# A change to a kernel

A Trainium2 kernel in raw Bass for eight cores. Each change is traced through the code before it is run; then its result is given, and at the end why.

## The reference

~~~python
import numpy as np
import jax
import jax.numpy as jnp
def _softmax(x, axis=-1):
    return jax.nn.softmax(x, axis=axis)
def _gelu(x):
    return jax.nn.gelu(x, approximate=True)
def _silu(x):
    return jax.nn.silu(x)
def _sigmoid(x):
    return jax.nn.sigmoid(x)
def _layernorm(x, axis=-1, eps=1e-5):
    m = jnp.mean(x, axis=axis, keepdims=True)
    v = jnp.var(x, axis=axis, keepdims=True)
    return (x - m) / jnp.sqrt(v + eps)
def _scatter_add(tgt, idx, src, axis=0):
    return tgt.at[idx].add(src)
def _segment_sum(src, seg, n):
    return jax.ops.segment_sum(src, seg, n)
kernel_name = 'mk_seq_preln_d1_jaxref_4096_51372c'
def setup_inputs(seed: int = 0):
    np.random.seed(seed)
    _w = jnp.asarray
    def _L0_attn_setup():
        import jax, jax.numpy as jnp
        import numpy as np
        B, C, L = (64, 512, 4096)
        key = jax.random.key(seed)
        x = jax.random.normal(key, (B, C, L), dtype=jnp.float32)
        return {'x': x}
    _L0_attn_in = _L0_attn_setup()
    def _L0_ffn_setup():
        import jax, jax.numpy as jnp
        import numpy as np
        B, S, DIN, DOUT = (4, 2048, 4096, 4096)
        key = jax.random.key(seed)
        k1, k2, k3 = jax.random.split(key, 3)
        x = jax.random.normal(k1, (B, S, DIN), dtype=jnp.float32)
        bound_w = 1.0 / np.sqrt(DIN)
        weight = jax.random.uniform(k2, (DOUT, DIN), minval=-bound_w, maxval=bound_w, dtype=jnp.float32)
        bias = jax.random.uniform(k3, (DOUT,), minval=-bound_w, maxval=bound_w, dtype=jnp.float32)
        kk = jnp.asarray(1.0, dtype=jnp.float32)
        aa = jnp.asarray(1.0, dtype=jnp.float32)
        return {'x': x, 'weight': weight, 'bias': bias, 'kk': kk, 'aa': aa}
    _L0_ffn_in = _L0_ffn_setup()
    _d = {
        "L0_attn_x": _L0_attn_in["x"],
        "L0_ffn_weight": _L0_ffn_in["weight"],
        "L0_ffn_bias": _L0_ffn_in["bias"],
        "L0_ffn_kk": _L0_ffn_in["kk"],
        "L0_ffn_aa": _L0_ffn_in["aa"],
    }
    _x0 = _d["L0_attn_x"]
    _d["L0_attn_x"] = jax.random.normal(jax.random.fold_in(jax.random.key(seed), 1), (1, 8192, 4096), dtype=_x0.dtype)
    del _x0
    return _d
def reference(L0_attn_x, L0_ffn_weight, L0_ffn_bias, L0_ffn_kk, L0_ffn_aa):
    def _L0_attn_ref(x):
        import jax, jax.numpy as jnp
        import numpy as np
        B, C, L = (64, 512, 4096)
        b, c, l = x.shape
        q = jnp.transpose(x, (2, 0, 1))
        scale = jnp.asarray(c, x.dtype) ** 0.5
        scores = jnp.einsum('lnc,lmc->lnm', q, q) / scale
        prob = jax.nn.softmax(scores, axis=-1)
        msg = jnp.einsum('lnm,lmc->lnc', prob, q)
        return x + jnp.transpose(msg, (1, 2, 0))
    def _L0_ffn_ref(x, weight, bias, kk, aa):
        import jax, jax.numpy as jnp
        import numpy as np
        B, S, DIN, DOUT = (4, 2048, 4096, 4096)
        w_b = aa * jnp.tanh(kk * weight)
        y = jnp.einsum('bsi,oi->bso', x, w_b)
        return y + bias
    x = L0_attn_x
    x = x + _L0_attn_ref(_layernorm(x, axis=-1))
    x = x + _L0_ffn_ref(_layernorm(x, axis=-1), L0_ffn_weight, L0_ffn_bias, L0_ffn_kk, L0_ffn_aa)
    return x
~~~

## The kernel

This version passes the check below.

~~~python
import contextlib
import numpy as np
import ml_dtypes
import concourse.bass as bass
import concourse.mybir as mybir
from concourse.bass_utils import run_bass_kernel_spmd
F32 = mybir.dt.float32
BF16 = mybir.dt.bfloat16
AF = mybir.ActivationFunctionType
ALU = mybir.AluOpType
EPS = 1e-5
NCORES = 8
D = 4096
TOK = 1024
NT = TOK // 128
NOT_ = D // 512
IC = D // 128
NW = 16
WPC = (IC * 512) // NW
NWS = 5
NTO = 16
_NC_CACHE = {}
def build_nc():
    nc = bass.Bass("TRN2", target_bir_lowering=False)
    x_h = nc.dram_tensor("x", [TOK, D], F32, kind="ExternalInput")
    w_h = nc.dram_tensor("w2d", [NOT_ * 128, IC * 512], F32, kind="ExternalInput")
    br_h = nc.dram_tensor("biasrow", [1, D], F32, kind="ExternalInput")
    kk_h = nc.dram_tensor("kk", [128, 1], F32, kind="ExternalInput")
    aa_h = nc.dram_tensor("aa", [128, 1], F32, kind="ExternalInput")
    id_h = nc.dram_tensor("ident", [128, 128], BF16, kind="ExternalInput")
    y_h = nc.dram_tensor("y", [TOK, D], F32, kind="ExternalOutput")
    es = contextlib.ExitStack()
    sb = nc.sbuf_tensor
    h2T = es.enter_context(sb("h2T", [128, NT * D], BF16))
    wp = [es.enter_context(sb(f"wp{i}", [128, IC * 512], BF16)) for i in range(2)]
    xs = [es.enter_context(sb(f"xs{i}", [128, D], F32)) for i in range(2)]
    h2b = es.enter_context(sb("h2b", [128, D], BF16))
    wr = es.enter_context(sb("wring", [128, NWS * WPC], F32))
    kk = es.enter_context(sb("kk_sb", [128, 1], F32))
    aa = es.enter_context(sb("aa_sb", [128, 1], F32))
    ident = es.enter_context(sb("ident_sb", [128, 128], BF16))
    stats = es.enter_context(sb("stats", [128, 96], F32))
    mv = es.enter_context(sb("mv", [128, 2], F32))
    sc = es.enter_context(sb("sc", [128, 8], F32))
    s1a = es.enter_context(sb("s1a", [128, NT], F32))
    b1a = es.enter_context(sb("b1a", [128, NT], F32))
    rbb = [es.enter_context(sb(f"rb{i}", [128, 512], F32)) for i in range(4)]
    outs = [es.enter_context(sb(f"outs{i}", [128, 512], F32)) for i in range(4)]
    ps_acc = [es.enter_context(nc.psum_tensor(f"ps_acc{i}", [128, 512], F32)) for i in range(4)]
    ps_tr = [es.enter_context(nc.psum_tensor(f"ps_tr{i}", [128, 512], F32)) for i in range(2)]
    ps_wu = es.enter_context(nc.psum_tensor("ps_wu", [128, 512], F32))
    sem = nc.semaphore
    s_const = es.enter_context(sem("s_const"))
    s_xin = [es.enter_context(sem(f"s_xin{i}")) for i in range(2)]
    s_rb = [es.enter_context(sem(f"s_rb{i}")) for i in range(4)]
    s_ywr = [es.enter_context(sem(f"s_ywr{i}")) for i in range(4)]
    s_wl = [es.enter_context(sem(f"s_wl{i}")) for i in range(NWS)]
    s_ba = [es.enter_context(sem(f"s_ba{i}")) for i in range(4)]
    s_bb = [es.enter_context(sem(f"s_bb{i}")) for i in range(4)]
    s_v = es.enter_context(sem("s_v"))
    s_sc = es.enter_context(sem("s_sc"))
    s_evT = es.enter_context(sem("s_evT"))
    s_evTo = es.enter_context(sem("s_evTo"))
    s_trT = es.enter_context(sem("s_trT"))
    s_wp = es.enter_context(sem("s_wp"))
    s_grp = es.enter_context(sem("s_grp"))
    s_ev = es.enter_context(sem("s_ev"))
    block = es.enter_context(nc.Block())
    GROUPS = [(ot, t) for ot in range(NOT_) for t in range(NT)]
    NG = len(GROUPS)
    last_g_of_ot = {ot: max(g for g, (o, _) in enumerate(GROUPS) if o == ot)
                    for ot in range(NOT_)}
    evac_after_tile = {t: [] for t in range(NT)}
    late_evacs = []
    prev_tile = 0
    for g, (ot, t) in enumerate(GROUPS[:8]):
        at = max(t + 2, prev_tile)
        if at <= NT - 1:
            evac_after_tile[at].append(g)
            prev_tile = at
        else:
            late_evacs.append(g)
    late_evacs += [g for g in range(8, NG)]
    @block.sync
    def _(sync):
        sync.dma_start(kk[:, :], kk_h[:, :]).then_inc(s_const, 16)
        sync.dma_start(aa[:, :], aa_h[:, :]).then_inc(s_const, 16)
        sync.dma_start(ident[:, :], id_h[:, :]).then_inc(s_const, 16)
        sync.dma_start(xs[0][:, :], x_h[0:128, :]).then_inc(s_xin[0], 16)
        sync.dma_start(xs[1][:, :], x_h[128:256, :]).then_inc(s_xin[1], 16)
        def load_x(t):
            sync.wait_ge(s_sc, 3 * (t - 2) + 3)
            sync.wait_ge(s_v, 4 * (t - 2) + 4)
            sync.dma_start(xs[t % 2][:, :], x_h[t * 128:(t + 1) * 128, :]).then_inc(s_xin[t % 2], 16)
        def rb(g):
            ot, t = GROUPS[g]
            sync.dma_start(rbb[g % 4][:, :],
                           x_h[t * 128:(t + 1) * 128, ot * 512:(ot + 1) * 512]).then_inc(s_rb[g % 4], 16)
        def finish(og):
            oot, ott = GROUPS[og]
            sync.wait_ge(s_ba[og % 4], 16 * (og // 4 + 1))
            sync.dma_start(y_h[ott * 128:(ott + 1) * 128, oot * 512:(oot + 1) * 512],
                           outs[og % 4][:, :]).then_inc(s_ywr[og % 4], 16)
        for g in range(4):
            rb(g)
        load_x(2)
        load_x(3)
        for g in range(4, NG):
            if g <= 7:
                load_x(g)
            sync.wait_ge(s_ev, g - 3)
            finish(g - 4)
            rb(g)
            if g >= NG - 2:
                sync.wait_ge(s_ev, g - 1)
                finish(g - 2)
        for og in range(NG - 2, NG):
            sync.wait_ge(s_ev, og + 1)
            finish(og)
        for i in range(4):
            sync.wait_ge(s_ywr[i], 16 * (NG // 4))
    @block.vector
    def _(vector):
        def emit_evac(g):
            ot, t = GROUPS[g]
            vector.wait_ge(s_grp, g + 1)
            vector.wait_ge(s_rb[g % 4], 16 * (g // 4 + 1))
            if g >= 4:
                vector.wait_ge(s_ywr[g % 4], 16 * ((g - 4) // 4 + 1))
            vector.scalar_tensor_tensor(outs[g % 4][:, :], rbb[g % 4][:, :],
                                        s1a[:, t:t + 1], ps_acc[g % 4][:, :],
                                        ALU.mult, ALU.add)
            vector.drain()
            vector.tensor_scalar(outs[g % 4][:, :], outs[g % 4][:, :],
                                 b1a[:, t:t + 1], None, ALU.add).then_inc(s_ev, 1)
        vector.wait_ge(s_const, 48)
        for t in range(NT):
            p = t % 2
            vector.wait_ge(s_xin[p], 16 * (t // 2 + 1))
            for j in range(8):
                vector.bn_stats(stats[:, 48 * p + 6 * j:48 * p + 6 * j + 6],
                                xs[p][:, 512 * j:512 * (j + 1)])
            vector.drain()
            vector.bn_aggr(mv[:, 0:2], stats[:, 48 * p:48 * p + 48])
            vector.drain()
            vector.tensor_scalar(sc[:, 1:2], mv[:, 1:2], EPS, None, ALU.add).then_inc(s_v, 1)
            vector.wait_ge(s_sc, 3 * t + 1)
            vector.reciprocal(sc[:, 2:3], sc[:, 0:1])
            vector.drain()
            vector.tensor_scalar(s1a[:, t:t + 1], sc[:, 2:3], 2.0, 1.0, ALU.mult, ALU.add)
            vector.scalar_tensor_tensor(b1a[:, t:t + 1], mv[:, 0:1], -2.0, sc[:, 2:3],
                                        ALU.mult, ALU.mult)
            vector.drain()
            vector.tensor_scalar(sc[:, 3:4], mv[:, 1:2], s1a[:, t:t + 1], s1a[:, t:t + 1],
                                 ALU.mult, ALU.mult)
            vector.reciprocal(sc[:, 4:5], s1a[:, t:t + 1])
            vector.drain()
            vector.tensor_mul(sc[:, 2:3], sc[:, 2:3], sc[:, 4:5])
            vector.tensor_scalar(sc[:, 1:2], sc[:, 3:4], EPS, None, ALU.add)
            vector.drain()
            for _ in range(1):
                vector.tensor_scalar(sc[:, 3:4], sc[:, 2:3], sc[:, 2:3], sc[:, 1:2],
                                     ALU.mult, ALU.mult)
                vector.drain()
                vector.tensor_scalar(sc[:, 3:4], sc[:, 3:4], -0.5, 1.5, ALU.mult, ALU.add)
                vector.drain()
                vector.tensor_mul(sc[:, 2:3], sc[:, 2:3], sc[:, 3:4])
                vector.drain()
            vector.tensor_mul(sc[:, 3:4], sc[:, 2:3], aa[:, :])
            vector.drain()
            vector.tensor_mul(sc[:, 6:7], s1a[:, t:t + 1], sc[:, 3:4])
            vector.scalar_tensor_tensor(sc[:, 7:8], mv[:, 0:1], -1.0, s1a[:, t:t + 1],
                                        ALU.mult, ALU.mult)
            vector.drain()
            vector.tensor_mul(sc[:, 7:8], sc[:, 7:8], sc[:, 3:4]).then_inc(s_v, 1)
            vector.drain()
            vector.tensor_scalar(h2b[:, 0:1024], xs[p][:, 0:1024], sc[:, 6:7],
                                 sc[:, 7:8], ALU.mult, ALU.add).then_inc(s_v, 1)
            vector.tensor_scalar(h2b[:, 1024:2048], xs[p][:, 1024:2048], sc[:, 6:7],
                                 sc[:, 7:8], ALU.mult, ALU.add).then_inc(s_v, 1)
            for k in range(1, 8, 2):
                vector.wait_ge(s_trT, 8 * t + k + 1)
                vector.tensor_copy(h2T[:, t * D + k * 512: t * D + (k + 1) * 512],
                                   ps_tr[1][:, :]).then_inc(s_evTo, 1)
            for g in evac_after_tile[t]:
                emit_evac(g)
        for g in late_evacs:
            emit_evac(g)
    @block.scalar
    def _(scalar):
        wl = [0]
        def issue_w():
            w = wl[0]
            while w < NOT_ * NW and w % NWS >= 3:
                w += 1
            if w >= NOT_ * NW:
                return
            ot, j = divmod(w, NW)
            sl = w % NWS
            scalar.dma_start(wr[:, sl * WPC:(sl + 1) * WPC],
                             w_h[ot * 128:(ot + 1) * 128, j * WPC:(j + 1) * WPC]).then_inc(s_wl[sl], 16)
            wl[0] = w + 1
        def tanh_batch(ot, lo=0, hi=NTO):
            for jop in range(lo, hi):
                w = ot * NW + jop
                sl = w % NWS
                scalar.wait_ge(s_wl[sl], 16 * (w // NWS + 1))
                scalar.activation(wp[ot % 2][:, jop * WPC:(jop + 1) * WPC],
                                  wr[:, sl * WPC:(sl + 1) * WPC],
                                  AF.Tanh, bias=0.0, scale=kk[:, :]).then_inc(s_wp, 1)
                scalar.drain()
                if sl < 3:
                    issue_w()
        def tile_block(t):
            scalar.wait_ge(s_v, 4 * t + 1)
            scalar.activation(sc[:, 0:1], sc[:, 1:2], AF.Sqrt).then_inc(s_sc, 1)
            scalar.drain()
            scalar.wait_ge(s_v, 4 * t + 2)
            if t > 0:
                scalar.wait_ge(s_trT, 8 * t)
            scalar.activation(h2b[:, 2048:3072], xs[t % 2][:, 2048:3072], AF.Identity,
                              bias=sc[:, 7:8], scale=sc[:, 6:7]).then_inc(s_sc, 1)
            scalar.activation(h2b[:, 3072:D], xs[t % 2][:, 3072:D], AF.Identity,
                              bias=sc[:, 7:8], scale=sc[:, 6:7]).then_inc(s_sc, 1)
            for k in range(0, 8, 2):
                scalar.wait_ge(s_trT, 8 * t + k + 1)
                scalar.copy(h2T[:, t * D + k * 512: t * D + (k + 1) * 512],
                            ps_tr[0][:, :]).then_inc(s_evT, 1)
        scalar.wait_ge(s_const, 48)
        scalar.wait_ge(s_xin[0], 16)
        for _ in range(3):
            issue_w()
        tile_block(0)
        tanh_batch(0)
        for t in range(1, NT):
            tile_block(t)
            if 1 <= t <= 4:
                tanh_batch(1, 4 * (t - 1), 4 * t)
        for ot in range(2, NOT_):
            scalar.wait_ge(s_grp, last_g_of_ot[ot - 2] + 1)
            tanh_batch(ot)
    @block.tensor
    def _(tensor):
        tensor.wait_ge(s_const, 48)
        for _ in range(60):
            tensor.matmul(ps_wu[:, 0:128], ident[:, :], ident[:, :], start=True, stop=True)
        for j in range(NWS):
            tensor.wait_ge(s_wl[j], 16)
            for _ in range(3):
                tensor.matmul(ps_wu[:, 0:128], ident[:, :], ident[:, :], start=True, stop=True)
        trg_ctr = [0]
        def emit_tg(t):
            for k in range(8):
                if k == 0:
                    tensor.wait_ge(s_v, 4 * t + 3)
                elif k == 2:
                    tensor.wait_ge(s_v, 4 * t + 4)
                elif k == 4:
                    tensor.wait_ge(s_sc, 3 * t + 2)
                elif k == 6:
                    tensor.wait_ge(s_sc, 3 * t + 3)
                trg = trg_ctr[0]
                if trg >= 2:
                    u = trg - 2
                    tensor.wait_ge(s_evT if u % 2 == 0 else s_evTo, u // 2 + 1)
                for q in range(4):
                    ic = 4 * k + q
                    mm = tensor.matmul(ps_tr[trg % 2][:, q * 128:(q + 1) * 128],
                                       h2b[:, ic * 128:(ic + 1) * 128], ident[:, :],
                                       start=True, stop=True)
                mm.then_inc(s_trT, 1)
                trg_ctr[0] += 1
        emitted_t = set()
        for g, (ot, t) in enumerate(GROUPS):
            first_of_ot = (t <= 1)
            if t not in emitted_t:
                emit_tg(t)
                emitted_t.add(t)
            if not first_of_ot:
                tensor.wait_ge(s_wp, NTO * (ot + 1))
            if ot > 0:
                tensor.wait_ge(s_evT, 4 * (t + 1))
                tensor.wait_ge(s_evTo, 4 * (t + 1))
            if g >= 4:
                tensor.wait_ge(s_ev, g - 3)
            for ic in range(IC):
                if first_of_ot and ic % 8 == 0:
                    tensor.wait_ge(s_wp, NTO * ot + ic // 2 + 4)
                if ot == 0 and ic % 4 == 0:
                    k = ic // 4
                    tensor.wait_ge(s_evT if k % 2 == 0 else s_evTo,
                                   4 * t + k // 2 + 1)
                mm = tensor.matmul(ps_acc[g % 4][:, :],
                                   h2T[:, t * D + ic * 128: t * D + (ic + 1) * 128],
                                   wp[ot % 2][:, ic * 512:(ic + 1) * 512],
                                   start=(ic == 0), stop=(ic == IC - 1))
            mm.then_inc(s_grp, 1)
    @block.gpsimd
    def _(gpsimd):
        gpsimd.wait_ge(s_const, 48)
        gpsimd.wait_ge(s_xin[0], 16)
        def issue_piece(w):
            ot, j = divmod(w, NW)
            sl = w % NWS
            if w >= NWS:
                gpsimd.wait_ge(s_wp, w - NWS + 1)
            gpsimd.dma_start(wr[:, sl * WPC:(sl + 1) * WPC],
                             w_h[ot * 128:(ot + 1) * 128,
                                 j * WPC:(j + 1) * WPC]).then_inc(s_wl[sl], 16)
        def evens(ot):
            for j in range(NW):
                w = ot * NW + j
                if w % NWS >= 3:
                    issue_piece(w)
        evens(0)
        evens(1)
        for g in range(NG):
            ot = g // NT
            if g % NT == 0 and ot + 1 >= 2 and ot + 1 < NOT_:
                evens(ot + 1)
            oot, ott = GROUPS[g]
            gpsimd.wait_ge(s_ev, g + 1)
            gpsimd.dma_start(outs[g % 4][:, :],
                             bass.AP(br_h, oot * 512, [[0, 128], [1, 512]]),
                             accum_op=ALU.add).then_inc(s_ba[g % 4], 16)
    es.close()
    return nc
def kernel(L0_attn_x, L0_ffn_weight, L0_ffn_bias, L0_ffn_kk, L0_ffn_aa):
    x = np.asarray(L0_attn_x, np.float32).reshape(8192, D)
    W = np.asarray(L0_ffn_weight, np.float32)
    bias = np.asarray(L0_ffn_bias, np.float32)
    kk_v = np.float32(np.asarray(L0_ffn_kk))
    aa_v = np.float32(np.asarray(L0_ffn_aa))
    w2d = np.ascontiguousarray(
        W.T.reshape(IC, 128, NOT_, 512).transpose(2, 1, 0, 3).reshape(NOT_ * 128, IC * 512))
    biasrow = np.ascontiguousarray(bias.reshape(1, D))
    kk_b = np.full((128, 1), kk_v, np.float32)
    aa_b = np.full((128, 1), aa_v, np.float32)
    ident = np.eye(128, dtype=ml_dtypes.bfloat16)
    if "nc" not in _NC_CACHE:
        _NC_CACHE["nc"] = build_nc()
    nc = _NC_CACHE["nc"]
    in_maps = []
    for c in range(NCORES):
        in_maps.append({
            "x": x[c * TOK:(c + 1) * TOK, :],
            "w2d": w2d,
            "biasrow": biasrow,
            "kk": kk_b,
            "aa": aa_b,
            "ident": ident,
        })
    res = run_bass_kernel_spmd(nc, in_maps, core_ids=list(range(NCORES)))
    out = np.concatenate([np.asarray(r["y"]) for r in res.results], axis=0)
    return out.reshape(1, 8192, D).astype(np.float32, copy=False)
~~~

## The check

Each version is built for the chip and then run in the instruction-level simulator with its race detector on. The run must end, and the outputs must be finite and agree with the reference within bounds. A version can fail by a data race, a semaphore race, a deadlock, NaN or inf, wrong values, a read of memory that it has not written, or a refusal by the build. The simulator fills memory that was never written with NaN and refuses most reads of bytes that still belong to an earlier tile.

## Change 1, to the kernel above

~~~diff
--- before.py
+++ after.py
@@ -6,6 +6,7 @@
 from concourse.bass_utils import run_bass_kernel_spmd
 F32 = mybir.dt.float32
 BF16 = mybir.dt.bfloat16
+I32 = mybir.dt.int32
 AF = mybir.ActivationFunctionType
 ALU = mybir.AluOpType
 EPS = 1e-5
@@ -13,316 +14,354 @@
 D = 4096
 TOK = 1024
 NT = TOK // 128
-NOT_ = D // 512
-IC = D // 128
-NW = 16
-WPC = (IC * 512) // NW
-NWS = 5
-NTO = 16
+NO = D // 512
+PPB = 16
+PW = 1024
+NCH = 4
+CW = D // NCH
+RING = 4
+NBANK = 6
+NRB = 4
+RS_MAGIC = float(0x5F1FFFF9)
+RS_A = 2.38924456
+RS_C = 0.703952253
+RS_B = 3.0 / (RS_C * RS_C)
+RS_K = 0.5 * RS_C * RS_C * RS_C
 _NC_CACHE = {}
+ARRIVAL = [("x", 0), ("w", 1), ("x", 1), ("w", 3), ("x", 2), ("w", 3), ("x", 3), ("w", 3),
+           ("x", 4), ("w", 3), ("x", 5), ("w", 8), ("x", 6), ("w", 6), ("x", 7)]
+JOIN = [1, 4, 7, 10, 13, 16]
+EARLY = 5
+JOIN6 = 4
+JOIN7 = 9
+POOL_TILES = 6
+def tensor_order():
+    todo = []
+    joined = []
+    for p in range(PPB + 1):
+        for t, j in enumerate(JOIN):
+            if j == p:
+                todo.append(("T", t))
+                todo += [("U", t, 0, q) for q in range(p)]
+                joined.append(t)
+        if p < PPB:
+            todo += [("U", t, 0, p) for t in joined]
+    for p in range(PPB):
+        for t, j in ((6, JOIN6), (7, JOIN7)):
+            if j == p:
+                todo.append(("T", t))
+                todo += [("U", t, 0, q) for q in range(PPB)]
+        todo += [("U", t, 1, p) for t in range(EARLY)]
+    for ot in range(1, NO):
+        for t in range(EARLY if ot == 1 else 0, NT):
+            todo += [("U", t, ot, p) for p in range(PPB)]
+    return todo
 def build_nc():
     nc = bass.Bass("TRN2", target_bir_lowering=False)
     x_h = nc.dram_tensor("x", [TOK, D], F32, kind="ExternalInput")
-    w_h = nc.dram_tensor("w2d", [NOT_ * 128, IC * 512], F32, kind="ExternalInput")
+    w_h = nc.dram_tensor("wpieces", [NO * PPB * 128, PW], F32, kind="ExternalInput")
     br_h = nc.dram_tensor("biasrow", [1, D], F32, kind="ExternalInput")
     kk_h = nc.dram_tensor("kk", [128, 1], F32, kind="ExternalInput")
     aa_h = nc.dram_tensor("aa", [128, 1], F32, kind="ExternalInput")
     id_h = nc.dram_tensor("ident", [128, 128], BF16, kind="ExternalInput")
     y_h = nc.dram_tensor("y", [TOK, D], F32, kind="ExternalOutput")
     es = contextlib.ExitStack()
-    sb = nc.sbuf_tensor
-    h2T = es.enter_context(sb("h2T", [128, NT * D], BF16))
-    wp = [es.enter_context(sb(f"wp{i}", [128, IC * 512], BF16)) for i in range(2)]
-    xs = [es.enter_context(sb(f"xs{i}", [128, D], F32)) for i in range(2)]
-    h2b = es.enter_context(sb("h2b", [128, D], BF16))
-    wr = es.enter_context(sb("wring", [128, NWS * WPC], F32))
-    kk = es.enter_context(sb("kk_sb", [128, 1], F32))
-    aa = es.enter_context(sb("aa_sb", [128, 1], F32))
-    ident = es.enter_context(sb("ident_sb", [128, 128], BF16))
-    stats = es.enter_context(sb("stats", [128, 96], F32))
-    mv = es.enter_context(sb("mv", [128, 2], F32))
-    sc = es.enter_context(sb("sc", [128, 8], F32))
-    s1a = es.enter_context(sb("s1a", [128, NT], F32))
-    b1a = es.enter_context(sb("b1a", [128, NT], F32))
-    rbb = [es.enter_context(sb(f"rb{i}", [128, 512], F32)) for i in range(4)]
-    outs = [es.enter_context(sb(f"outs{i}", [128, 512], F32)) for i in range(4)]
-    ps_acc = [es.enter_context(nc.psum_tensor(f"ps_acc{i}", [128, 512], F32)) for i in range(4)]
-    ps_tr = [es.enter_context(nc.psum_tensor(f"ps_tr{i}", [128, 512], F32)) for i in range(2)]
-    ps_wu = es.enter_context(nc.psum_tensor("ps_wu", [128, 512], F32))
-    sem = nc.semaphore
-    s_const = es.enter_context(sem("s_const"))
-    s_xin = [es.enter_context(sem(f"s_xin{i}")) for i in range(2)]
-    s_rb = [es.enter_context(sem(f"s_rb{i}")) for i in range(4)]
-    s_ywr = [es.enter_context(sem(f"s_ywr{i}")) for i in range(4)]
-    s_wl = [es.enter_context(sem(f"s_wl{i}")) for i in range(NWS)]
-    s_ba = [es.enter_context(sem(f"s_ba{i}")) for i in range(4)]
-    s_bb = [es.enter_context(sem(f"s_bb{i}")) for i in range(4)]
-    s_v = es.enter_context(sem("s_v"))
-    s_sc = es.enter_context(sem("s_sc"))
-    s_evT = es.enter_context(sem("s_evT"))
-    s_evTo = es.enter_context(sem("s_evTo"))
-    s_trT = es.enter_context(sem("s_trT"))
-    s_wp = es.enter_context(sem("s_wp"))
-    s_grp = es.enter_context(sem("s_grp"))
-    s_ev = es.enter_context(sem("s_ev"))
+    def sb(name, shape, dt):
+        return es.enter_context(nc.sbuf_tensor(name, shape, dt))
+    h2T = sb("h2T", [128, NT * D], BF16)
+    wp = [sb(f"wp{i}", [128, PPB * PW], BF16) for i in range(2)]
+    xs = [sb(f"xs{i}", [128, D], F32) for i in range(2)]
+    h2b = sb("h2b", [128, D], BF16)
+    wr = [sb(f"wr{i}", [128, PW], F32) for i in range(RING)]
+    rb = [sb(f"rb{i}", [128, 512], F32) for i in range(NRB)]
+    outs = [sb(f"outs{i}", [128, 512], F32) for i in range(NRB)]
+    bb = [sb(f"bb{i}", [128, 512], F32) for i in range(2)]
+    kk = sb("kk_sb", [128, 1], F32)
+    aa = sb("aa_sb", [128, 1], F32)
+    aak = sb("aak", [128, 1], F32)
+    ident = sb("ident_sb", [128, 128], BF16)
+    stats = sb("stats", [128, 48], F32)
+    mv = sb("mv", [128, 2], F32)
+    sc = sb("sc", [128, 8], F32)
+    cf = [sb(f"cf{i}", [128, 2], F32) for i in range(2)]
+    s1a = sb("s1a", [128, NT], F32)
+    b1a = sb("b1a", [128, NT], F32)
+    acc = [es.enter_context(nc.psum_tensor(f"acc{i}", [128, 512], F32)) for i in range(NBANK)]
+    ptr = [es.enter_context(nc.psum_tensor(f"ptr{i}", [128, CW], BF16)) for i in range(2)]
+    def sem(name):
+        return es.enter_context(nc.semaphore(name))
+    s_const = sem("s_const")
+    s_x = [[sem(f"s_x{i}_{c}") for c in range(NCH)] for i in range(2)]
+    s_w = [sem(f"s_w{i}") for i in range(RING)]
+    s_rb = [sem(f"s_rb{i}") for i in range(NRB)]
+    s_bb = [sem(f"s_bb{i}") for i in range(2)]
+    s_y = [sem(f"s_y{i}") for i in range(NRB)]
+    s_z = [sem(f"s_z{i}") for i in range(NRB)]
+    s_cf = sem("s_cf")
+    s_nA = sem("s_nA")
+    s_nP = sem("s_nP")
+    s_tr = sem("s_tr")
+    s_eA = sem("s_eA")
+    s_eD = sem("s_eD")
+    s_wt = sem("s_wt")
+    s_grp = sem("s_grp")
+    s_ev = sem("s_ev")
+    todo = tensor_order()
+    closed, bank_of, bank_free = [], {}, {}
+    free = [(i, 0) for i in range(NBANK)]
+    for u in todo:
+        if u[0] == "U" and u[3] == 0:
+            bank_of[u[1], u[2]], bank_free[u[1], u[2]] = free.pop(0)
+        if u[0] == "U" and u[3] == PPB - 1:
+            closed.append((u[1], u[2]))
+            free.append((bank_of[u[1], u[2]], len(closed)))
+    nth = {g: i for i, g in enumerate(closed)}
+    last_of = {ot: max(nth[g] for g in closed if g[1] == ot) for ot in range(NO)}
+    NG = len(closed)
+    def act_chunks(t):
+        return (0, 1) if t < POOL_TILES else (0, 1, 2, 3)
+    nA, nP = {}, {}
+    for t in range(NT):
+        for c in range(NCH):
+            if c in act_chunks(t):
+                nA[t, c] = len(nA) + 1
+            else:
+                nP[t, c] = len(nP) + 1
+    def wait_normalized(eng, t, c):
+        if (t, c) in nA:
+            eng.wait_ge(s_nA, nA[t, c])
+        else:
+            eng.wait_ge(s_nP, nP[t, c])
+    def wait_transposed(eng, t, c):
+        eng.wait_ge(s_eA if c % 2 == 0 else s_eD, 2 * t + c // 2 + 1)
     block = es.enter_context(nc.Block())
-    GROUPS = [(ot, t) for ot in range(NOT_) for t in range(NT)]
-    NG = len(GROUPS)
-    last_g_of_ot = {ot: max(g for g, (o, _) in enumerate(GROUPS) if o == ot)
-                    for ot in range(NOT_)}
-    evac_after_tile = {t: [] for t in range(NT)}
-    late_evacs = []
-    prev_tile = 0
-    for g, (ot, t) in enumerate(GROUPS[:8]):
-        at = max(t + 2, prev_tile)
-        if at <= NT - 1:
-            evac_after_tile[at].append(g)
-            prev_tile = at
-        else:
-            late_evacs.append(g)
-    late_evacs += [g for g in range(8, NG)]
     @block.sync
     def _(sync):
+        sync.dma_start(ident[:, :], id_h[:, :]).then_inc(s_const, 16)
         sync.dma_start(kk[:, :], kk_h[:, :]).then_inc(s_const, 16)
         sync.dma_start(aa[:, :], aa_h[:, :]).then_inc(s_const, 16)
-        sync.dma_start(ident[:, :], id_h[:, :]).then_inc(s_const, 16)
-        sync.dma_start(xs[0][:, :], x_h[0:128, :]).then_inc(s_xin[0], 16)
-        sync.dma_start(xs[1][:, :], x_h[128:256, :]).then_inc(s_xin[1], 16)
         def load_x(t):
-            sync.wait_ge(s_sc, 3 * (t - 2) + 3)
-            sync.wait_ge(s_v, 4 * (t - 2) + 4)
-            sync.dma_start(xs[t % 2][:, :], x_h[t * 128:(t + 1) * 128, :]).then_inc(s_xin[t % 2], 16)
-        def rb(g):
-            ot, t = GROUPS[g]
-            sync.dma_start(rbb[g % 4][:, :],
-                           x_h[t * 128:(t + 1) * 128, ot * 512:(ot + 1) * 512]).then_inc(s_rb[g % 4], 16)
-        def finish(og):
-            oot, ott = GROUPS[og]
-            sync.wait_ge(s_ba[og % 4], 16 * (og // 4 + 1))
-            sync.dma_start(y_h[ott * 128:(ott + 1) * 128, oot * 512:(oot + 1) * 512],
-                           outs[og % 4][:, :]).then_inc(s_ywr[og % 4], 16)
-        for g in range(4):
-            rb(g)
-        load_x(2)
-        load_x(3)
-        for g in range(4, NG):
-            if g <= 7:
-                load_x(g)
-            sync.wait_ge(s_ev, g - 3)
-            finish(g - 4)
-            rb(g)
-            if g >= NG - 2:
-                sync.wait_ge(s_ev, g - 1)
-                finish(g - 2)
-        for og in range(NG - 2, NG):
-            sync.wait_ge(s_ev, og + 1)
-            finish(og)
-        for i in range(4):
-            sync.wait_ge(s_ywr[i], 16 * (NG // 4))
+            for c in range(NCH):
+                if t >= 2:
+                    wait_normalized(sync, t - 2, c)
+                sync.dma_start(xs[t % 2][:, c * CW:(c + 1) * CW],
+                               x_h[t * 128:(t + 1) * 128, c * CW:(c + 1) * CW]).then_inc(s_x[t % 2][c], 16)
+        def load_w(w):
+            if w >= RING:
+                sync.wait_ge(s_wt, w - RING + 1)
+            sync.dma_start(wr[w % RING][:, :],
+                           w_h[w * 128:(w + 1) * 128, :]).then_inc(s_w[w % RING], 16)
+        w = 0
+        for kind, n in ARRIVAL:
+            if kind == "x":
+                load_x(n)
+            else:
+                for _ in range(n):
+                    load_w(w)
+                    w += 1
+        while w < NO * PPB:
+            load_w(w)
+            w += 1
+        for i in range(NG - NT, NG):
+            t, ot = closed[i]
+            sync.wait_ge(s_ev, i + 1)
+            sync.dma_start(y_h[t * 128:(t + 1) * 128, ot * 512:(ot + 1) * 512],
+                           outs[i % NRB][:, :]).then_inc(s_z[i % NRB], 16)
+        for i in range(NRB):
+            sync.wait_ge(s_y[i], 16 * ((NG - NT) // NRB))
+            sync.wait_ge(s_z[i], 16 * (NT // NRB))
+    @block.gpsimd
+    def _(gpsimd):
+        def normalize(t):
+            gpsimd.wait_ge(s_cf, t + 1)
+            for c in (2, 3):
+                if t > 0:
+                    gpsimd.wait_ge(s_tr, 4 * (t - 1) + c + 1)
+                gpsimd.tensor_scalar(h2b[:, c * CW:(c + 1) * CW], xs[t % 2][:, c * CW:(c + 1) * CW],
+                                     cf[t % 2][:, 0:1], cf[t % 2][:, 1:2],
+                                     ALU.mult, ALU.add).then_inc(s_nP, 1)
+        def load_bias(ot):
+            if ot >= 2:
+                gpsimd.wait_ge(s_ev, last_of[ot - 2] + 1)
+            gpsimd.dma_start(bb[ot % 2][:, :],
+                             bass.AP(br_h, ot * 512, [[0, 128], [1, 512]])).then_inc(s_bb[ot % 2], 16)
+        def load_res(i):
+            t, ot = closed[i]
+            if i >= NRB:
+                gpsimd.wait_ge(s_ev, i - NRB + 1)
+            gpsimd.dma_start(rb[i % NRB][:, :],
+                             x_h[t * 128:(t + 1) * 128, ot * 512:(ot + 1) * 512]).then_inc(s_rb[i % NRB], 16)
+        for t in range(POOL_TILES):
+            normalize(t)
+        load_bias(0)
+        load_bias(1)
+        for i in range(NRB):
+            load_res(i)
+        for i in range(NG):
+            t, ot = closed[i]
+            gpsimd.wait_ge(s_ev, i + 1)
+            if i < NG - NT:
+                gpsimd.dma_start(y_h[t * 128:(t + 1) * 128, ot * 512:(ot + 1) * 512],
+                                 outs[i % NRB][:, :]).then_inc(s_y[i % NRB], 16)
+            if i + NRB < NG:
+                load_res(i + NRB)
+            for o in range(2, NO):
+                if last_of[o - 2] == i:
+                    load_bias(o)
     @block.vector
     def _(vector):
-        def emit_evac(g):
-            ot, t = GROUPS[g]
-            vector.wait_ge(s_grp, g + 1)
-            vector.wait_ge(s_rb[g % 4], 16 * (g // 4 + 1))
-            if g >= 4:
-                vector.wait_ge(s_ywr[g % 4], 16 * ((g - 4) // 4 + 1))
-            vector.scalar_tensor_tensor(outs[g % 4][:, :], rbb[g % 4][:, :],
-                                        s1a[:, t:t + 1], ps_acc[g % 4][:, :],
+        def rsqrt(v, y, tmp):
+            vector.tensor_scalar(y.bitcast(I32), v.bitcast(I32), -0.5, RS_MAGIC, ALU.mult, ALU.add)
+            vector.drain()
+            vector.tensor_scalar(tmp, y, y, v, ALU.mult, ALU.mult)
+            vector.drain()
+            vector.scalar_tensor_tensor(y, tmp, -RS_A, y, ALU.add, ALU.mult)
+            vector.drain()
+            vector.tensor_scalar(tmp, y, y, v, ALU.mult, ALU.mult)
+            vector.drain()
+            vector.scalar_tensor_tensor(y, tmp, -RS_B, y, ALU.add, ALU.mult)
+            vector.drain()
+        def coefficients(t):
+            p = t % 2
+            for c in range(NCH):
+                vector.wait_ge(s_x[p][c], 16 * (t // 2 + 1))
+                for j in range(2):
+                    k = 2 * c + j
+                    vector.bn_stats(stats[:, 6 * k:6 * k + 6], xs[p][:, 512 * k:512 * (k + 1)])
+            vector.drain()
+            vector.bn_aggr(mv[:, 0:2], stats[:, 0:48])
+            vector.drain()
+            mean, var = mv[:, 0:1], mv[:, 1:2]
+            v, y, tmp, s6 = sc[:, 0:1], sc[:, 1:2], sc[:, 2:3], sc[:, 3:4]
+            s1 = s1a[:, t:t + 1]
+            vector.tensor_scalar(v, var, EPS, None, ALU.add)
+            vector.drain()
+            rsqrt(v, y, tmp)
+            vector.tensor_scalar(s1, y, 2.0 * RS_K, 1.0, ALU.mult, ALU.add)
+            vector.tensor_scalar(b1a[:, t:t + 1], y, mean, -2.0 * RS_K, ALU.mult, ALU.mult)
+            vector.drain()
+            vector.tensor_scalar(tmp, var, s1, s1, ALU.mult, ALU.mult)
+            vector.drain()
+            vector.tensor_scalar(v, tmp, EPS, None, ALU.add)
+            vector.drain()
+            rsqrt(v, y, tmp)
+            if t >= 2:
+                for c in range(NCH):
+                    wait_normalized(vector, t - 2, c)
+            vector.tensor_scalar(cf[p][:, 0:1], y, s1, aak[:, :], ALU.mult, ALU.mult)
+            vector.drain()
+            vector.tensor_scalar(cf[p][:, 1:2], cf[p][:, 0:1], mean, -1.0,
+                                 ALU.mult, ALU.mult).then_inc(s_cf, 1)
+        def evict_transposed(t):
+            for c in (1, 3):
+                vector.wait_ge(s_tr, 4 * t + c + 1)
+                vector.tensor_copy(h2T[:, t * D + c * CW:t * D + (c + 1) * CW],
+                                   ptr[1][:, :]).then_inc(s_eD, 1)
+        def evict(i):
+            t, ot = closed[i]
+            r, o = rb[i % NRB], outs[i % NRB]
+            vector.wait_ge(s_rb[i % NRB], 16 * (i // NRB + 1))
+            vector.wait_ge(s_bb[ot % 2], 16 * (ot // 2 + 1))
+            vector.scalar_tensor_tensor(r[:, :], r[:, :], s1a[:, t:t + 1], bb[ot % 2][:, :],
                                         ALU.mult, ALU.add)
             vector.drain()
-            vector.tensor_scalar(outs[g % 4][:, :], outs[g % 4][:, :],
-                                 b1a[:, t:t + 1], None, ALU.add).then_inc(s_ev, 1)
+            if i >= NG - NT + NRB:
+                vector.wait_ge(s_z[i % NRB], 16 * ((i - NG + NT) // NRB))
+            elif i >= NRB:
+                vector.wait_ge(s_y[i % NRB], 16 * (i // NRB))
+            vector.wait_ge(s_grp, i + 1)
+            vector.scalar_tensor_tensor(o[:, :], acc[bank_of[t, ot]][:, :], b1a[:, t:t + 1], r[:, :],
+                                        ALU.add, ALU.add).then_inc(s_ev, 1)
         vector.wait_ge(s_const, 48)
+        vector.tensor_scalar(aak[:, :], aa[:, :], RS_K, None, ALU.mult)
+        done = 0
         for t in range(NT):
-            p = t % 2
-            vector.wait_ge(s_xin[p], 16 * (t // 2 + 1))
-            for j in range(8):
-                vector.bn_stats(stats[:, 48 * p + 6 * j:48 * p + 6 * j + 6],
-                                xs[p][:, 512 * j:512 * (j + 1)])
-            vector.drain()
-            vector.bn_aggr(mv[:, 0:2], stats[:, 48 * p:48 * p + 48])
-            vector.drain()
-            vector.tensor_scalar(sc[:, 1:2], mv[:, 1:2], EPS, None, ALU.add).then_inc(s_v, 1)
-            vector.wait_ge(s_sc, 3 * t + 1)
-            vector.reciprocal(sc[:, 2:3], sc[:, 0:1])
-            vector.drain()
-            vector.tensor_scalar(s1a[:, t:t + 1], sc[:, 2:3], 2.0, 1.0, ALU.mult, ALU.add)
-            vector.scalar_tensor_tensor(b1a[:, t:t + 1], mv[:, 0:1], -2.0, sc[:, 2:3],
-                                        ALU.mult, ALU.mult)
-            vector.drain()
-            vector.tensor_scalar(sc[:, 3:4], mv[:, 1:2], s1a[:, t:t + 1], s1a[:, t:t + 1],
-                                 ALU.mult, ALU.mult)
-            vector.reciprocal(sc[:, 4:5], s1a[:, t:t + 1])
-            vector.drain()
-            vector.tensor_mul(sc[:, 2:3], sc[:, 2:3], sc[:, 4:5])
-            vector.tensor_scalar(sc[:, 1:2], sc[:, 3:4], EPS, None, ALU.add)
-            vector.drain()
-            for _ in range(1):
-                vector.tensor_scalar(sc[:, 3:4], sc[:, 2:3], sc[:, 2:3], sc[:, 1:2],
-                                     ALU.mult, ALU.mult)
-                vector.drain()
-                vector.tensor_scalar(sc[:, 3:4], sc[:, 3:4], -0.5, 1.5, ALU.mult, ALU.add)
-                vector.drain()
-                vector.tensor_mul(sc[:, 2:3], sc[:, 2:3], sc[:, 3:4])
-                vector.drain()
-            vector.tensor_mul(sc[:, 3:4], sc[:, 2:3], aa[:, :])
-            vector.drain()
-            vector.tensor_mul(sc[:, 6:7], s1a[:, t:t + 1], sc[:, 3:4])
-            vector.scalar_tensor_tensor(sc[:, 7:8], mv[:, 0:1], -1.0, s1a[:, t:t + 1],
-                                        ALU.mult, ALU.mult)
-            vector.drain()
-            vector.tensor_mul(sc[:, 7:8], sc[:, 7:8], sc[:, 3:4]).then_inc(s_v, 1)
-            vector.drain()
-            vector.tensor_scalar(h2b[:, 0:1024], xs[p][:, 0:1024], sc[:, 6:7],
-                                 sc[:, 7:8], ALU.mult, ALU.add).then_inc(s_v, 1)
-            vector.tensor_scalar(h2b[:, 1024:2048], xs[p][:, 1024:2048], sc[:, 6:7],
-                                 sc[:, 7:8], ALU.mult, ALU.add).then_inc(s_v, 1)
-            for k in range(1, 8, 2):
-                vector.wait_ge(s_trT, 8 * t + k + 1)
-                vector.tensor_copy(h2T[:, t * D + k * 512: t * D + (k + 1) * 512],
-                                   ps_tr[1][:, :]).then_inc(s_evTo, 1)
-            for g in evac_after_tile[t]:
-                emit_evac(g)
-        for g in late_evacs:
-            emit_evac(g)
+            coefficients(t)
+            evict_transposed(t)
+            if t >= 5:
+                upto = next((j for j, u in enumerate(todo) if u == ("T", t + 1)), len(todo))
+                n = sum(1 for u in todo[:upto] if u[0] == "U" and u[3] == PPB - 1) if t + 1 < NT else done
+                while done < n:
+                    evict(done)
+                    done += 1
+        while done < NG:
+            evict(done)
+            done += 1
     @block.scalar
     def _(scalar):
-        wl = [0]
-        def issue_w():
-            w = wl[0]
-            while w < NOT_ * NW and w % NWS >= 3:
-                w += 1
-            if w >= NOT_ * NW:
-                return
-            ot, j = divmod(w, NW)
-            sl = w % NWS
-            scalar.dma_start(wr[:, sl * WPC:(sl + 1) * WPC],
-                             w_h[ot * 128:(ot + 1) * 128, j * WPC:(j + 1) * WPC]).then_inc(s_wl[sl], 16)
-            wl[0] = w + 1
-        def tanh_batch(ot, lo=0, hi=NTO):
-            for jop in range(lo, hi):
-                w = ot * NW + jop
-                sl = w % NWS
-                scalar.wait_ge(s_wl[sl], 16 * (w // NWS + 1))
-                scalar.activation(wp[ot % 2][:, jop * WPC:(jop + 1) * WPC],
-                                  wr[:, sl * WPC:(sl + 1) * WPC],
-                                  AF.Tanh, bias=0.0, scale=kk[:, :]).then_inc(s_wp, 1)
-                scalar.drain()
-                if sl < 3:
-                    issue_w()
-        def tile_block(t):
-            scalar.wait_ge(s_v, 4 * t + 1)
-            scalar.activation(sc[:, 0:1], sc[:, 1:2], AF.Sqrt).then_inc(s_sc, 1)
-            scalar.drain()
-            scalar.wait_ge(s_v, 4 * t + 2)
-            if t > 0:
-                scalar.wait_ge(s_trT, 8 * t)
-            scalar.activation(h2b[:, 2048:3072], xs[t % 2][:, 2048:3072], AF.Identity,
-                              bias=sc[:, 7:8], scale=sc[:, 6:7]).then_inc(s_sc, 1)
-            scalar.activation(h2b[:, 3072:D], xs[t % 2][:, 3072:D], AF.Identity,
-                              bias=sc[:, 7:8], scale=sc[:, 6:7]).then_inc(s_sc, 1)
-            for k in range(0, 8, 2):
-                scalar.wait_ge(s_trT, 8 * t + k + 1)
-                scalar.copy(h2T[:, t * D + k * 512: t * D + (k + 1) * 512],
-                            ps_tr[0][:, :]).then_inc(s_evT, 1)
+        def tanh_piece(w):
+            ot, p = divmod(w, PPB)
+            if p == 0 and ot >= 2:
+                scalar.wait_ge(s_grp, last_of[ot - 2] + 1)
+            scalar.wait_ge(s_w[w % RING], 16 * (w // RING + 1))
+            scalar.activation(wp[ot % 2][:, p * PW:(p + 1) * PW], wr[w % RING][:, :],
+                              AF.Tanh, bias=0.0, scale=kk[:, :]).then_inc(s_wt, 1)
+        def normalize(t):
+            scalar.wait_ge(s_cf, t + 1)
+            for c in act_chunks(t):
+                if t > 0:
+                    scalar.wait_ge(s_tr, 4 * (t - 1) + c + 1)
+                scalar.activation(h2b[:, c * CW:(c + 1) * CW], xs[t % 2][:, c * CW:(c + 1) * CW],
+                                  AF.Identity, bias=cf[t % 2][:, 1:2],
+                                  scale=cf[t % 2][:, 0:1]).then_inc(s_nA, 1)
+        def evict_transposed(t):
+            for c in (0, 2):
+                scalar.wait_ge(s_tr, 4 * t + c + 1)
+                scalar.copy(h2T[:, t * D + c * CW:t * D + (c + 1) * CW],
+                            ptr[0][:, :]).then_inc(s_eA, 1)
         scalar.wait_ge(s_const, 48)
-        scalar.wait_ge(s_xin[0], 16)
-        for _ in range(3):
-            issue_w()
-        tile_block(0)
-        tanh_batch(0)
-        for t in range(1, NT):
-            tile_block(t)
-            if 1 <= t <= 4:
-                tanh_batch(1, 4 * (t - 1), 4 * t)
-        for ot in range(2, NOT_):
-            scalar.wait_ge(s_grp, last_g_of_ot[ot - 2] + 1)
-            tanh_batch(ot)
+        w = 0
+        tile = 0
+        for kind, n in ARRIVAL:
+            if kind == "w":
+                for _ in range(n):
+                    tanh_piece(w)
+                    w += 1
+                normalize(tile)
+                evict_transposed(tile)
+                tile += 1
+        normalize(tile)
+        evict_transposed(tile)
+        while w < NO * PPB:
+            tanh_piece(w)
+            w += 1
     @block.tensor
     def _(tensor):
         tensor.wait_ge(s_const, 48)
         for _ in range(60):
-            tensor.matmul(ps_wu[:, 0:128], ident[:, :], ident[:, :], start=True, stop=True)
-        for j in range(NWS):
-            tensor.wait_ge(s_wl[j], 16)
-            for _ in range(3):
-                tensor.matmul(ps_wu[:, 0:128], ident[:, :], ident[:, :], start=True, stop=True)
-        trg_ctr = [0]
-        def emit_tg(t):
-            for k in range(8):
-                if k == 0:
-                    tensor.wait_ge(s_v, 4 * t + 3)
-                elif k == 2:
-                    tensor.wait_ge(s_v, 4 * t + 4)
-                elif k == 4:
-                    tensor.wait_ge(s_sc, 3 * t + 2)
-                elif k == 6:
-                    tensor.wait_ge(s_sc, 3 * t + 3)
-                trg = trg_ctr[0]
-                if trg >= 2:
-                    u = trg - 2
-                    tensor.wait_ge(s_evT if u % 2 == 0 else s_evTo, u // 2 + 1)
-                for q in range(4):
-                    ic = 4 * k + q
-                    mm = tensor.matmul(ps_tr[trg % 2][:, q * 128:(q + 1) * 128],
-                                       h2b[:, ic * 128:(ic + 1) * 128], ident[:, :],
-                                       start=True, stop=True)
-                mm.then_inc(s_trT, 1)
-                trg_ctr[0] += 1
-        emitted_t = set()
-        for g, (ot, t) in enumerate(GROUPS):
-            first_of_ot = (t <= 1)
-            if t not in emitted_t:
-                emit_tg(t)
-                emitted_t.add(t)
-            if not first_of_ot:
-                tensor.wait_ge(s_wp, NTO * (ot + 1))
-            if ot > 0:
-                tensor.wait_ge(s_evT, 4 * (t + 1))
-                tensor.wait_ge(s_evTo, 4 * (t + 1))
-            if g >= 4:
-                tensor.wait_ge(s_ev, g - 3)
-            for ic in range(IC):
-                if first_of_ot and ic % 8 == 0:
-                    tensor.wait_ge(s_wp, NTO * ot + ic // 2 + 4)
-                if ot == 0 and ic % 4 == 0:
-                    k = ic // 4
-                    tensor.wait_ge(s_evT if k % 2 == 0 else s_evTo,
-                                   4 * t + k // 2 + 1)
-                mm = tensor.matmul(ps_acc[g % 4][:, :],
-                                   h2T[:, t * D + ic * 128: t * D + (ic + 1) * 128],
-                                   wp[ot % 2][:, ic * 512:(ic + 1) * 512],
-                                   start=(ic == 0), stop=(ic == IC - 1))
-            mm.then_inc(s_grp, 1)
-    @block.gpsimd
-    def _(gpsimd):
-        gpsimd.wait_ge(s_const, 48)
-        gpsimd.wait_ge(s_xin[0], 16)
-        def issue_piece(w):
-            ot, j = divmod(w, NW)
-            sl = w % NWS
-            if w >= NWS:
-                gpsimd.wait_ge(s_wp, w - NWS + 1)
-            gpsimd.dma_start(wr[:, sl * WPC:(sl + 1) * WPC],
-                             w_h[ot * 128:(ot + 1) * 128,
-                                 j * WPC:(j + 1) * WPC]).then_inc(s_wl[sl], 16)
-        def evens(ot):
-            for j in range(NW):
-                w = ot * NW + j
-                if w % NWS >= 3:
-                    issue_piece(w)
-        evens(0)
-        evens(1)
-        for g in range(NG):
-            ot = g // NT
-            if g % NT == 0 and ot + 1 >= 2 and ot + 1 < NOT_:
-                evens(ot + 1)
-            oot, ott = GROUPS[g]
-            gpsimd.wait_ge(s_ev, g + 1)
-            gpsimd.dma_start(outs[g % 4][:, :],
-                             bass.AP(br_h, oot * 512, [[0, 128], [1, 512]]),
-                             accum_op=ALU.add).then_inc(s_ba[g % 4], 16)
+            tensor.matmul(acc[0][:, 0:128], ident[:, :], ident[:, :], start=True, stop=True)
+        seen_w = 0
+        seen_t = set()
+        for u in todo:
+            if u[0] == "T":
+                t = u[1]
+                for c in range(NCH):
+                    wait_normalized(tensor, t, c)
+                    i = 4 * t + c
+                    if i >= 2:
+                        wait_transposed(tensor, (i - 2) // 4, (i - 2) % 4)
+                    for q in range(8):
+                        mm = tensor.transpose(ptr[i % 2][:, q * 128:(q + 1) * 128],
+                                              h2b[:, c * CW + q * 128:c * CW + (q + 1) * 128], ident[:, :])
+                    mm.then_inc(s_tr, 1)
+                continue
+            _, t, ot, p = u
+            if ot * PPB + p >= seen_w:
+                seen_w = ot * PPB + p + 1
+                tensor.wait_ge(s_wt, seen_w)
+            if (t, p // 4) not in seen_t:
+                seen_t.add((t, p // 4))
+                wait_transposed(tensor, t, p // 4)
+            if p == 0 and bank_free[t, ot]:
+                tensor.wait_ge(s_ev, bank_free[t, ot])
+            for q in range(2):
+                k = 2 * p + q
+                mm = tensor.matmul(acc[bank_of[t, ot]][:, :],
+                                   h2T[:, t * D + k * 128:t * D + (k + 1) * 128],
+                                   wp[ot % 2][:, k * 512:(k + 1) * 512],
+                                   start=(k == 0), stop=(k == 2 * PPB - 1))
+            if p == PPB - 1:
+                mm.then_inc(s_grp, 1)
     es.close()
     return nc
 def kernel(L0_attn_x, L0_ffn_weight, L0_ffn_bias, L0_ffn_kk, L0_ffn_aa):
@@ -331,8 +370,8 @@
     bias = np.asarray(L0_ffn_bias, np.float32)
     kk_v = np.float32(np.asarray(L0_ffn_kk))
     aa_v = np.float32(np.asarray(L0_ffn_aa))
-    w2d = np.ascontiguousarray(
-        W.T.reshape(IC, 128, NOT_, 512).transpose(2, 1, 0, 3).reshape(NOT_ * 128, IC * 512))
+    wpieces = np.ascontiguousarray(
+        W.T.reshape(PPB, 2, 128, NO, 512).transpose(3, 0, 2, 1, 4).reshape(NO * PPB * 128, PW))
     biasrow = np.ascontiguousarray(bias.reshape(1, D))
     kk_b = np.full((128, 1), kk_v, np.float32)
     aa_b = np.full((128, 1), aa_v, np.float32)
@@ -344,7 +383,7 @@
     for c in range(NCORES):
         in_maps.append({
             "x": x[c * TOK:(c + 1) * TOK, :],
-            "w2d": w2d,
+            "wpieces": wpieces,
             "biasrow": biasrow,
             "kk": kk_b,
             "aa": aa_b,
~~~

### Trace

1. Hunks in order.
 - Constants: `I32`, `PPB=16`, `PW=1024`, `NCH=4`, `CW=1024`, `RING=4`, `NBANK=6`, `NRB=4`, the `RS_*` numbers, `ARRIVAL`, `JOIN`.
 - `tensor_order()`: a static list of T (transpose) and U (two-matmul) units.
 - Buffers: four `wr`, `bb[2]`, `cf[2]`, `aak`; PSUM `acc[6]` F32, `ptr[2]` BF16; a new semaphore set.
 - Sync: chunked x loads, all weight loads, the last eight y writes.
 - GpSimd: normalizes chunks 2 and 3 of tiles 0-5, loads bias and residual, writes y for i<56.
 - Vector: integer-seeded rsqrt, coefficients, odd transposed chunks, evictions.
 - Scalar: tanh, the other normalize chunks, even transposed chunks.
 - Tensor: walks `todo`.
 - Host: `wpieces` layout.

2. Space. PSUM: `acc` takes 6 banks, and `ptr` is 1024 x 2 B = 2048 B, one bank each: 8 of 8. SBUF: 65536 + 65536 + 32768 + 8192 + 16384 + 8192 + 8192 + 4096 = 208896 B. The small tensors padded to 32 B are kk 32, aa 32, aak 32, ident 256, stats 192, mv 32, sc 32, cf 64, s1a 32, b1a 32 = 736. The total is 209632 against about 208 KiB. It fits, with about 3200 B left.

3. Order and banks. At p=1 comes T0, with U(0,0,0), U(0,0,1). Joins at 4, 7, 10, 13 take banks 1-4. At p=15 tiles 0-4 close as i=0..4, leaving free = (5,0),(0,1)..(4,5). T5 at p=16 pops bank 5 and closes as i=5, appending (5,6). U(0..4,1,0) pop (0,1)..(4,5). T6 at p=4 pops (5,6), closes i=6; T7 at p=9 pops (5,7), closes i=7. Then ot 1 tiles 0-4 close as 8..12, and tiles 5-7 as 13..15. Is the free list ever empty at a pop? After the five ot 1 pops it still holds (5,6), so no. Each reuse waits `s_ev >= bank_free`, the count of the previous owner's eviction.

4. Accumulation flags. Up to six groups are open at once, each in its own bank, so one group's `start` does not clear another's bits (the Trainium skill, PSUM page: the zero region is one bank). The warm-up writes `acc[0]` and the later k=0 matmul has `start=True` in the same in-order queue.

5. Transposes. `ptr[i % 2]` is BF16 and `h2b` is BF16; outputs are unit-step runs of 128 starting on 4 bytes, the form that page says lands correctly. For i=2 the wait is `wait_transposed(0,0)`: s_eA>=1. For i=31 it is (7,1): s_eD>=15. Parity of c equals parity of i, so `ptr[0]` belongs to scalar reads and `ptr[1]` to vector reads. No bank is written while read.

6. Deadlock: tensor against scalar. Scalar does 1 tanh, tile 0, 3 tanh, tile 1, 3, tile 2, 3, tile 3, 3, tile 4, 8, tile 5, 6, tile 6, tile 7. Before T1 tensor needs s_wt 4: 1+3=4. Before T2, 7: 7. T3 10, T4 13: equal. T5 needs 16, and 21 are issued before tile 5. T6 needs 20 of 27; T7 needs 25 of 27. The tanh of w=32 waits `s_grp >= 8`, reached at U(7,0,15), after tile 7 which scalar already served. It holds.

7. Sync. `load_w(4)` waits s_wt>=1; `load_w(9)` waits 6, tanh pieces already loaded. x3 waits the normalization of tile 1, needing w1-3, issued before it. `load_w(20)` waits 17; scalar reaches tanh 16 after tile 4, whose x4 precedes in the queue. x6 waits tile 4; w26 waits 23, after tile 5, whose x5 is loaded. x7 waits tile 5. No cycle appears.

8. Vector. With t<5 there are no evictions, and tensor needs none up to T5. At t=5, `upto` is T6's position, n=6: evictions 0-5 follow. Their s_grp counts precede T6 in tensor order; their residuals come from GpSimd after `normalize(5)`, which needs only s_cf 6 and s_tr up to 20. T6 needs s_ev up to 5 before it, supplied. At t=6, n=7 covers i=6, and U(7,0,0) needs 7. At t=7 `done` stays. Eviction 4 waits s_y[0]>=16, issued by GpSimd after s_ev 1. Closed.

9. Semaphore reuse. s_y residue 0 gets i=0,4..52: 14 increments, 224. Eviction 56 waits 16*14=224. Evictions 60-63 wait s_z>=16, posted by sync for 56-59. The final waits are 224 and 32. Does any second DMA overlap the first on one semaphore? y DMA i+4 follows s_ev i+5, whose eviction waited for DMA i. s_rb's next load follows the eviction that waited on it; s_w follows s_wt; s_x follows normalization, which follows vector's waits. s_bb[0] for ot 2 is issued after s_ev 8, past evictions 0-7. Each of these is ordered by a full count; the three s_const loads do overlap, and their waiters take the total, 48.

10. Overwrites. `h2b` chunk c waits s_tr 4(t-1)+c+1 on both writers; at t=6 scalar overwrites GpSimd's chunk 2 only after s_tr 23, which followed s_nP. `cf[p]` is rewritten after all four chunks of t-2. `xs` chunk c reloads after normalized(t-2,c), itself after s_cf and hence after bn_stats with its drain. `wp[0]` waits s_grp 8 and `wp[1]` waits 16. `rb` and `outs` are covered by s_ev, s_y and s_z.

11. Same-engine vector reads. The vector page warns that back-to-back dependent operations read stale data. In `rsqrt` every operation is followed by a drain. `s1` is drained before `tmp` uses it; `cf[p][:,0:1]` is drained before the second coefficient. `aak` is followed by the drain in `coefficients(0)` long before use. `evict` drains between its two halves. The last read of `mv` is separated from the next `bn_aggr` by a drain.

12. Rsqrt arithmetic. The int32 view is converted to fp32, times -0.5 plus 1595932665, stored as int32: magic minus half the bits, rounding by at most some dozens of bit steps. First step: y1' = (v y² - A) y = -y1/C. Second: (v y1²/C² - 3/C²)(-y1/C) = (3 - v y1²) y1/C³; times 0.5 C³ this is Newton's step. RS_K appears in `s1`, `b1a` and `aak`, once each. The negative sign cancels over two steps. Is `bitcast` on a slice legal? The same 4-byte size keeps shape and alignment; the builder's own code is not printed.

13. Values. With one batch row the softmax is 1, so the block gives x + 2·ln: s1 = 1+2r, b = -2rm. The second norm has mean m, variance s1²·var; cf0 = r2·s1·aa, cf1 = -cf0·m. Eviction forms x·s1 + bias, then adds acc + b1a. One PSUM input only. GpSimd touches SBUF only; float immediates and pointers are F32.

14. Layout. Input row = p·256+q·128+r; `transpose(3,0,2,1,4)` gives rows (ot,p,r), columns (q,512). `wp` column k·512 with k=2p+q matches `h2T` block k. Chunk p//4 covers k=8c..8c+7, the 1024 columns evicted.

15. Weighing. No fault was found. The riskiest new access is reuse of bank 5 by (6,0) and (7,0) among open groups, closed by `tensor.wait_ge(s_ev, bank_free[t, ot])`. The remaining doubt is builder acceptance of `bitcast` and the int32 arithmetic. The forecast is a pass.

Verdict before the run: it passes the check (chance of passing: 88 in 100).

### Result

The version passed the check.

## Why change 1 passed

A near version deadlocked:

~~~text
DeadlockException: Deadlock detected!
simulate(): machine quiescent with 5 timeline(s) still parked — deadlock:
  Core 0: DVE waits for PE, PE waits for DVE.
  Core 0: DVE is stuck at I-1151 (EventSemaphore, just before kernel.py:269): s_grp (Sem130) is 7 and must be >= 8. PE I-2678 (Matmult, kernel.py:355) would add 1, but comes 35 instructions after I-2643, where PE is stuck; 56 more instructions would add to it.
  Core 0: PE is stuck at I-2643 (EventSemaphore, just before kernel.py:355): s_ev (Sem131) is 7 and must be >= 9. DVE I-1152 (TensorScalarPtr, kernel.py:269) would add 1, but comes 1 instruction after I-1151, where DVE is stuck; 56 more instructions would add to it.
[cut]
~~~

From that version to this one (the hunks that bear on the fault; 3 others are left out):

~~~diff
--- before.py
+++ after.py
@@ -107,13 +108,13 @@
     s_ev = sem("s_ev")
     todo = tensor_order()
-    opened, closed = [], []
+    closed, bank_of, bank_free = [], {}, {}
+    free = [(i, 0) for i in range(NBANK)]
     for u in todo:
         if u[0] == "U" and u[3] == 0:
-            opened.append((u[1], u[2]))
+            bank_of[u[1], u[2]], bank_free[u[1], u[2]] = free.pop(0)
         if u[0] == "U" and u[3] == PPB - 1:
             closed.append((u[1], u[2]))
-    bank_of = {g: i % NBANK for i, g in enumerate(opened)}
+            free.append((bank_of[u[1], u[2]], len(closed)))
     nth = {g: i for i, g in enumerate(closed)}
-    bank_free = {g: nth[opened[i - NBANK]] + 1 for i, g in enumerate(opened) if i >= NBANK}
     last_of = {ot: max(nth[g] for g in closed if g[1] == ot) for ot in range(NO)}
     NG = len(closed)
@@ -349,5 +353,5 @@
                 seen_t.add((t, p // 4))
                 wait_transposed(tensor, t, p // 4)
-            if p == 0 and (t, ot) in bank_free:
+            if p == 0 and bank_free[t, ot]:
                 tensor.wait_ge(s_ev, bank_free[t, ot])
             for q in range(2):
~~~

The place most likely to break is the bank given to `(7, 0)`. `tensor_order()` opens groups 0-4 of ot 0, `(5,0)`, then `(0..4, 1)`, `(6,0)`, `(7,0)`. It closes `(6,0)` as i=6 and `(7,0)` as i=7, while `(0,1)` closes only as i=8.

The near version took banks by opening order. `(7,0)` is opened[12], so it got bank 12 % 6 = 0. Its previous owner, opened[6] = `(0,1)`, has nth 8, so `bank_free` was 9. TensorE therefore waited for s_ev 9 before the first matmul of `(7,0)`, though the matmuls closing `(7,0)` and `(0,1)` come later in its own queue. VectorE, seven evictions done, waited for s_grp 8, which `(7,0)` must give. The message shows this pair: s_ev 7 needs 9, s_grp 7 needs 8.

Here `free.append((bank_of[u[1], u[2]], len(closed)))` returns a bank only once its group has closed in TensorE's order. `(7,0)` pops (5, 7), and eviction 6 supplies s_ev 7. The rule comes from code and message: an in-order queue must not wait for an event that needs its own later instructions. Three other hunks between the two versions are not printed here; the deadlock message names only `s_grp` and `s_ev`.

The trace in hindsight. Step 3 decided it, with step 8: it ran the free list to (5,6) and (5,7), and step 8 supplied s_ev 7 through n=7. The recount agrees: 736 and 209632 bytes, 14 increments giving 224, s_tr 23, and the tanh counts 4, 21 and 27. Step 12 left `bitcast` open because the builder's code is not printed, and step 2 took 32-byte padding as given. The pass settles that the build accepts the slice `bitcast` and fits the memory, and that the int32 seed is accurate enough in the simulator. Nothing here was run on a chip.

To carry over. When a change interleaves accumulation groups over a few PSUM banks, list their opening and closing order and check that each bank wait names a group that closes earlier in TensorE's own stream.
